# Gate scoring: a two-slot SBUF ring for the transposed chunks, SBUF-to-SBUF stores into the resident chunk tensor, and a new order of work within each engine's step

A Trainium2 kernel in raw Bass, reviewed for correctness before it was run.

## The reference

~~~python
import numpy as np
import jax
import jax.numpy as jnp
def _softmax(x, axis=-1):
    return jax.nn.softmax(x, axis=axis)
def _gelu(x):
    return jax.nn.gelu(x, approximate=True)
def _silu(x):
    return jax.nn.silu(x)
def _sigmoid(x):
    return jax.nn.sigmoid(x)
def _layernorm(x, axis=-1, eps=1e-05):
    m = jnp.mean(x, axis=axis, keepdims=True)
    v = jnp.var(x, axis=axis, keepdims=True)
    return (x - m) / jnp.sqrt(v + eps)
def _scatter_add(tgt, idx, src, axis=0):
    return tgt.at[idx].add(src)
def _segment_sum(src, seg, n):
    return jax.ops.segment_sum(src, seg, n)
kernel_name = 'mk_lm_tower_d1_tok_ids768_r4_8e33c2'
def setup_inputs(seed: int=0):
    np.random.seed(seed)
    _w = jnp.asarray
    def _rec_inputs():
        import jax
        import jax.numpy as jnp
        _rk = jax.random.key(seed)
        x = jax.random.randint(jax.random.fold_in(_rk, 1), (64, 256), 0, 12564, jnp.int32)
        return x
    x = _rec_inputs()
    def _L0_tok_setup():
        import jax, jax.numpy as jnp
        import numpy as np
        QMAX = 127.0
        key = jax.random.key(seed)
        k1, k2, k3 = jax.random.split(key, 3)
        vocab, d = (50257, 192)
        B, S = (8, 512)
        x = jax.random.randint(k1, (B, S), 0, vocab, dtype=jnp.int64)
        weight = jax.random.normal(k2, (vocab, d), dtype=jnp.float32)
        weight_scale = jax.random.uniform(k3, (1,), dtype=jnp.float32, minval=0.01, maxval=1.0)
        return {'x': x, 'weight': weight, 'weight_scale': weight_scale}
    _L0_tok_all = _L0_tok_setup()
    _L0_tok_in = {k: v for k, v in _L0_tok_all.items() if k in ('weight', 'weight_scale')}
    del _L0_tok_all
    def _L0_attn_setup():
        import jax, jax.numpy as jnp
        import numpy as np
        NUM_HEADS = 12
        def _l2_dist(Q):
            sq = jnp.sum(Q * Q, axis=-1)
            d2 = sq[..., :, None] + sq[..., None, :] - 2.0 * jnp.einsum('bhnd,bhmd->bhnm', Q, Q)
            d2 = jnp.maximum(d2, 0.0)
            return jnp.where(d2 > 0, jnp.sqrt(jnp.where(d2 > 0, d2, 1.0)), 0.0)
        key = jax.random.key(seed)
        k1, k2, k3 = jax.random.split(key, 3)
        B, N, E = (8, 256, 192)
        x = jax.random.normal(k1, (B, N, E), dtype=jnp.float32)
        W_qkv = jax.random.normal(k2, (2 * E, E), dtype=jnp.float32) * E ** (-0.5)
        W_out = jax.random.normal(k3, (E, E), dtype=jnp.float32) * E ** (-0.5)
        b_out = jnp.zeros((E,), dtype=jnp.float32)
        return {'x': x, 'W_qkv': W_qkv, 'W_out': W_out, 'b_out': b_out}
    _L0_attn_all = _L0_attn_setup()
    _L0_attn_in = {k: v for k, v in _L0_attn_all.items() if k in ('W_qkv', 'W_out', 'b_out')}
    del _L0_attn_all
    def _L0_ffn_setup():
        import math
        import jax, jax.numpy as jnp
        import numpy as np
        B, L, D = (8, 1024, 192)
        E = 16
        TOP_K = 2
        F_EXP = 4 * D
        F_SH = F_EXP * 2 // 4
        key = jax.random.key(seed)
        ks = jax.random.split(key, 8)
        s = lambda fan_in: 1.0 / math.sqrt(fan_in)
        return {'hidden_states': jax.random.normal(ks[0], (B, L, D), jnp.float32), 'gate_weight': jax.random.uniform(ks[1], (E, D), jnp.float32, -s(D), s(D)), 'Wg': jax.random.uniform(ks[2], (E, F_EXP, D), jnp.float32, -s(D), s(D)), 'Wu': jax.random.uniform(ks[3], (E, F_EXP, D), jnp.float32, -s(D), s(D)), 'Wd': jax.random.uniform(ks[4], (E, D, F_EXP), jnp.float32, -s(F_EXP), s(F_EXP)), 'Ws_g': jax.random.uniform(ks[5], (F_SH, D), jnp.float32, -s(D), s(D)), 'Ws_u': jax.random.uniform(ks[6], (F_SH, D), jnp.float32, -s(D), s(D)), 'Ws_d': jax.random.uniform(ks[7], (D, F_SH), jnp.float32, -s(F_SH), s(F_SH))}
    _L0_ffn_all = _L0_ffn_setup()
    _L0_ffn_in = {k: v for k, v in _L0_ffn_all.items() if k in ('gate_weight', 'Wg', 'Wu', 'Wd', 'Ws_g', 'Ws_u', 'Ws_d')}
    del _L0_ffn_all
    return {'x': x, 'L0_tok_weight': _L0_tok_in['weight'], 'L0_tok_weight_scale': _L0_tok_in['weight_scale'], 'L0_attn_W_qkv': _L0_attn_in['W_qkv'], 'L0_attn_W_out': _L0_attn_in['W_out'], 'L0_attn_b_out': _L0_attn_in['b_out'], 'L0_ffn_gate_weight': _L0_ffn_in['gate_weight'], 'L0_ffn_Wg': _L0_ffn_in['Wg'], 'L0_ffn_Wu': _L0_ffn_in['Wu'], 'L0_ffn_Wd': _L0_ffn_in['Wd'], 'L0_ffn_Ws_g': _L0_ffn_in['Ws_g'], 'L0_ffn_Ws_u': _L0_ffn_in['Ws_u'], 'L0_ffn_Ws_d': _L0_ffn_in['Ws_d']}
def reference(x, L0_tok_weight, L0_tok_weight_scale, L0_attn_W_qkv, L0_attn_W_out, L0_attn_b_out, L0_ffn_gate_weight, L0_ffn_Wg, L0_ffn_Wu, L0_ffn_Wd, L0_ffn_Ws_g, L0_ffn_Ws_u, L0_ffn_Ws_d):
    import jax
    import jax.numpy as jnp
    def _L0_tok_ref(x, weight, weight_scale):
        import jax, jax.numpy as jnp
        import numpy as np
        QMAX = 127.0
        w = jnp.round(jnp.clip(weight / weight_scale, -QMAX, QMAX))
        out = jnp.take(w, x, axis=0) * weight_scale
        return out.astype(jnp.float32)
    def _L0_attn_ref(x, W_qkv, W_out, b_out):
        import jax, jax.numpy as jnp
        import numpy as np
        NUM_HEADS = 12
        def _l2_dist(Q):
            sq = jnp.sum(Q * Q, axis=-1)
            d2 = sq[..., :, None] + sq[..., None, :] - 2.0 * jnp.einsum('bhnd,bhmd->bhnm', Q, Q)
            d2 = jnp.maximum(d2, 0.0)
            return jnp.where(d2 > 0, jnp.sqrt(jnp.where(d2 > 0, d2, 1.0)), 0.0)
        B, N, E = x.shape
        H = NUM_HEADS
        D = E // H
        scale = D ** (-0.5)
        qkv = x @ W_qkv.T
        qk, v = jnp.split(qkv, 2, axis=-1)
        Q = qk.reshape(B, N, H, D).transpose(0, 2, 1, 3)
        V = v.reshape(B, N, H, D).transpose(0, 2, 1, 3)
        dist = _l2_dist(Q)
        attn = jax.nn.softmax(-dist * scale, axis=-1)
        out = jnp.einsum('bhnm,bhmd->bhnd', attn, V)
        out = out.transpose(0, 2, 1, 3).reshape(B, N, E)
        return out @ W_out.T + b_out
    def _L0_ffn_ref(hidden_states, gate_weight, Wg, Wu, Wd, Ws_g, Ws_u, Ws_d):
        import math
        import jax, jax.numpy as jnp
        import numpy as np
        B, L, D = (8, 1024, 192)
        E = 16
        TOP_K = 2
        F_EXP = 4 * D
        F_SH = F_EXP * 2 // 4
        b, l, d = hidden_states.shape
        n = b * l
        x = hidden_states.reshape(n, d)
        scores = jax.nn.sigmoid(x @ gate_weight.T)
        capacity = math.ceil(n / E * TOP_K)
        topk_score, topk_ids = jax.lax.top_k(scores.T, capacity)
        xg = x[topk_ids]
        gate = jax.nn.silu(jnp.einsum('ecd,efd->ecf', xg, Wg))
        up = jnp.einsum('ecd,efd->ecf', xg, Wu)
        out = jnp.einsum('ecf,edf->ecd', gate * up, Wd)
        out = out * topk_score[..., None]
        y = jnp.zeros((n, d), x.dtype).at[topk_ids.reshape(-1)].add(out.reshape(-1, d))
        y = y.reshape(b, l, d)
        shared = jax.nn.silu(hidden_states @ Ws_g.T) * (hidden_states @ Ws_u.T) @ Ws_d.T
        return y + shared
    h = _L0_tok_ref(x, L0_tok_weight, L0_tok_weight_scale)
    h = h + _L0_attn_ref(_layernorm(h, axis=-1), L0_attn_W_qkv, L0_attn_W_out, L0_attn_b_out)
    h = h + _L0_ffn_ref(_layernorm(h, axis=-1), L0_ffn_gate_weight, L0_ffn_Wg, L0_ffn_Wu, L0_ffn_Wd, L0_ffn_Ws_g, L0_ffn_Ws_u, L0_ffn_Ws_d)
    return h
_drawn_inputs = setup_inputs
def setup_inputs(seed=0):
    import zlib
    import numpy as np
    out = dict(_drawn_inputs(seed))
    spreads = {'L0_attn_b_out': (0.0, 0.1)}
    factors = {}
    for name, (base, spread) in spreads.items():
        noise = np.random.default_rng([zlib.crc32(name.encode()), seed]).standard_normal(out[name].shape)
        drawn = base * np.exp(spread * noise) if base else spread * noise
        out[name] = jnp.asarray(drawn.astype(out[name].dtype))
    for name, factor in factors.items():
        out[name] = (out[name] * factor).astype(out[name].dtype)
    return out
~~~

## The kernel before

This version passed the check below.

Parts that the change does not touch are left out, as marked.

~~~python
from contextlib import ExitStack
import numpy as np
import concourse.bass as bass
from concourse import mybir
ALU = mybir.AluOpType
ACT = mybir.ActivationFunctionType
AX = mybir.AxisListType
F32 = mybir.dt.float32
F16 = mybir.dt.float16
I32 = mybir.dt.int32
U32 = mybir.dt.uint32
P = 128
D = 192
REST = D - P
HEADS = 12
HD = D // HEADS
SEQ = 256
STEPS = SEQ // P
PACK = 3 * P
SPLIT = 64.0
CHUNKS = ((0, 0), (1, 1), (2, 0), (3, 1), (0, 2))
EPS = 1e-5
QMAX = 127.0
ROUND = 1.5 * 2.0 ** 23
VROW = HEADS * (HD + 1)
GROUP = 4
# ... lines 27 to 57 left out
class Mem:
# ... lines 59 to 70 left out
    def sb(self, name, shape, dt):
        return self.ctx.enter_context(self.nc.sbuf_tensor(f"{self.name}_{name}", shape, dt))
    def ps(self, name, shape, dt):
        return self.ctx.enter_context(self.nc.psum_tensor(f"{self.name}_{name}", shape, dt))
    def bank(self, name, dt=F32):
        return self.ps(name, [P, 2048 // (4 if dt == F32 else 2)], dt)
    def sem(self, name):
        self.used.append(self.nc.alloc_semaphore(name=f"{self.name}_{name}"))
        return self.used[-1]
    def sems(self, name, n):
        return [self.sem(f"{name}{i}") for i in range(n)]
    def block(self):
        return self.ctx.enter_context(self.nc.Block())
def make_constants(nc, top, ws_dram, x_dram, dims):
    NT = dims["NT"]
# ... lines 86 to 126 left out
def make_stacks(nc, k, name, jobs):
    tiles = jobs
    with Mem(nc, name) as m:
        nat = m.sb("nat", [P, 2, D], F32)
        parts = m.sb("parts", [P, 2, 4 * P], F16)
        turned = [m.bank(f"turned{i}", F16)[:, 0:4 * P].rearrange("p (c n) -> p c n", c=4) for i in range(2)]
        loaded = m.sems("loaded", 2)
        hi_done, lo_done, twice, turned_done, kept = (m.sem(x) for x in ("hi", "lo", "twice", "turned_done", "kept"))
        block = m.block()
        @block.sync
        def _(sp):
            for i, (src, n, dst) in enumerate(tiles):
                need(sp, lo_done, i - 1)
                sp.dma_start(nat[0:n, i % 2, :], src).then_inc(loaded[i % 2], 16)
        @block.scalar
        def _(act):
            for i, (src, n, dst) in enumerate(tiles):
                act.wait_ge(loaded[i % 2], 16 * (i // 2 + 1))
                need(act, turned_done, i - 1)
# ... lines 146 to 148 left out
        def _(dve):
            for i, (src, n, dst) in enumerate(tiles):
                dve.wait_ge(hi_done, i + 1)
                nc.vector.scalar_tensor_tensor(out=parts[0:n, i % 2, 2 * P:2 * P + D], in0=nat[0:n, i % 2, :],
                                               scalar=SPLIT, in1=parts[0:n, i % 2, 0:D], op0=ALU.mult,
                                               op1=ALU.subtract).then_inc(lo_done, 1)
                dve.wait_ge(turned_done, i + 1)
                block_of = turned[i % 2][:, :, 0:n]
                if len(dst.shape) == 4:
                    block_of = block_of.rearrange("p c (a b) -> p c a b", b=dst.shape[3])
                nc.vector.tensor_copy(dst, block_of).then_inc(kept, 1)
        @block.gpsimd
        def _(pool):
            for i, (src, n, dst) in enumerate(tiles):
                pool.wait_ge(lo_done, i + 1)
                for c in (0, 2 * P):
# ... lines 165 to 167 left out
        def _(pe):
            for i, (src, n, dst) in enumerate(tiles):
                pe.wait_ge(twice, i + 1)
                need(pe, kept, i - 1)
# ... lines 172 to 182 left out
def embed_and_project(nc, k, dims, emb, b_out, wqkv, stack_dram, v_dram, h_dram):
    NB = dims["NB"]
    with Mem(nc, "emb") as m:
# ... lines 186 to 196 left out
        pack = m.sb("pack", [P, 2, STEPS, PACK], F16)
        chunks = m.sb("chunks", [P, 2, 3, SEQ], F16)
        bias = m.sb("bias", [P, D], F32)
        wide_picks = m.sb("wide_picks", [P, 2, HEADS, HD], F32)
# ... lines 201 to 210 left out
        (bias_in, quarters, set_up, h0_done, scaled, clipped, rounded, hb_done, stat_done, aggr_done, std_done, rstd_done,
         xn_done, hi_done, lo_done, turned, chunks_done, q_mm, v_mm, qhi_done, qlo_done, qsq_done, v_done,
         s_mm, shi_done, slo_done) = (m.sem(x) for x in (
             "bias_in", "quarters", "set_up", "h0_done", "scaled", "clipped", "rounded", "hb_done", "stat_done", "aggr_done",
             "std_done", "rstd_done", "xn_done", "hi_done", "lo_done", "turned", "chunks_done", "q_mm",
             "v_mm", "qhi_done", "qlo_done", "qsq_done", "v_done", "s_mm", "shi_done", "slo_done"))
        got = m.sems("got", 2)
        h_out, v_out, stack_out = m.sems("h_out", 2), m.sems("v_out", 2), m.sems("stack_out", 2)
        inv = 1.0 / SPLIT
        WRITES = 3
# ... lines 221 to 317 left out
        def _(act):
# ... lines 319 to 345 left out
            def keep_chunks(t):
                if t.live(NB):
                    a = t.slot(2)
                    act.wait_ge(turned, t.times(1, 1))
                    need(act, v_mm, t.times(1, -1))
                    nc.scalar.copy(chunks[:, a], chunk_ps[:, 0:3]).then_inc(chunks_done, 1)
            def split(t):
                if t.live(NB):
                    a = t.slot(2)
                    act.wait_ge(xn_done, t.times(1, 1))
                    need(act, turned, t.times(1, -1))
                    nc.scalar.copy(pack[:, a, :, 0:D], xn[:, a]).then_inc(hi_done, 1)
            def keep_squares(t):
                if t.live(NB):
                    a = t.slot(2)
                    act.wait_ge(s_mm, t.times(1, 1))
                    nc.scalar.copy(s_parts[:, a, 0, :], s_ps[a]).then_inc(shi_done, 1)
            def step(i):
                deviations(i.back(1))
# ... lines 365 to 371 left out
        def _(pe):
            pe.wait_ge(set_up, 2)
            def step(i):
                t = i.back(3)
                if t.live(NB):
# ... lines 377 to 379 left out
                    for half, n in ((0, P), (1, REST)):
                        for c, (w, x) in enumerate(CHUNKS):
                            last = pe.matmul(q_ps[a][0:n, half, :], wqkv[:, w, half * P:half * P + n], chunks[:, a, x, :],
                                             start=c == 0, stop=c == len(CHUNKS) - 1)
                    last.then_inc(q_mm, 1)
                    need(pe, v_done, t.times(1, -1))
                    for s in range(STEPS):
                        for c, (w, x) in enumerate(CHUNKS):
                            last = pe.matmul(v_ps[a][:, s, :], chunks[:, a, x, s * P:(s + 1) * P], wqkv[:, w, D:2 * D],
                                             start=c == 0, stop=c == len(CHUNKS) - 1)
                    last.then_inc(v_mm, 1)
                t = i.back(2)
# ... lines 392 to 435 left out
def attention(nc, k, dims, w_out, mv, stack_dram, v_dram, h_dram, h1_dram):
    NB, group = dims["NB"], dims["group"]
    R = 2 * group
    lag, out, turned_at, post = R - 1, R, R + 1, R + 2
    inv = 1.0 / SPLIT
    W = 3 * P
    with Mem(nc, "att") as m:
# ... lines 443 to 450 left out
        pack = m.sb("pack", [P, STEPS, PACK], F16)
        chunks = m.sb("chunks", [P, 3, SEQ], F16)
        hb = m.sb("hb", [P, 2, STEPS, D], F32)
        h1 = m.sb("h1", [P, 2, STEPS, D], F32)
        stats = m.sb("stats", [P, STEPS, 6], F32)
        d_ps = [m.bank(f"d_ps{i}") for i in range(3)]
        t_ps = m.bank("t_ps")[:].rearrange("p (h n) -> p h n", n=P)
        o_ps = m.ps("o_ps", [P, 4, SEQ], F32)
        x_ps = m.bank("x_ps")
        c_ps = m.bank("c_ps", F16)[:].rearrange("p (c n) -> p c n", n=SEQ)
        (set_up, dist_mm, clamped, rooted, exped, turned, e10_done, pv_done, o_done, ot_done, recip_done, att_done,
         hi_done, lo_done, xt_done, chunks_done, wo_done, h1_done, stat_done, aggr_done, apart) = (m.sem(x) for x in (
# ... lines 463 to 465 left out
        padded = m.sem("padded")
        stack_in, v_in, hb_in, h1_out = (m.sems(x, 2) for x in ("stack_in", "v_in", "hb_in", "h1_out"))
        LOADS = 8
        block = m.block()
# ... lines 470 to 492 left out
        def _(sp):
            sp.wait_ge(set_up, 8)
            sp.wait_ge(padded, 1)
            def load(t):
# ... lines 497 to 505 left out
                for part in range(2):
                    for copy in range(2):
                        at_row = (2 * part + copy) * HD
                        sp.dma_start(flat(fixed[at_row:at_row + HD, a]),
                                     rows[part * HD:(part + 1) * HD, :]).then_inc(stack_in[a], 16)
# ... lines 511 to 535 left out
        def _(pe):
            def distances(i, heads):
# ... lines 538 to 540 left out
                for h in heads:
                    if h == 0:
                        pe.wait_ge(stack_in[a], i.use(2, 16 * LOADS, 16 * LOADS))
                    need(pe, clamped, i.times(HEADS, h - 2))
                    pe.matmul(d_ps[h % 3][:, 0:SEQ], fixed[:, a, h, 0:P], moving[:, a, h, :], start=True, stop=True)
                    pe.matmul(d_ps[h % 3][:, SEQ:W], fixed[:, a, h, P:SEQ], moving[:, a, h, P:SEQ],
                              start=True, stop=True).then_inc(dist_mm, 1)
            def turn(v, g):
# ... lines 549 to 586 left out
            def turn_pack(r):
                if r.live(NB):
                    pe.wait_ge(lo_done, r.times(1, 1))
                    need(pe, chunks_done, r.times(1, 0))
                    for s in range(STEPS):
                        for c in range(3):
                            last = pe.transpose(c_ps[:, c, s * P:(s + 1) * P], pack[:, s, c * P:(c + 1) * P], k["eye16"][:])
                    last.then_inc(xt_done, 1)
            def project(r):
                if r.live(NB):
# ... lines 597 to 601 left out
                    for s in range(STEPS):
                        for c, (w, x) in enumerate(CHUNKS):
                            last = pe.matmul(x_ps[:, s * D:(s + 1) * D], chunks[:, x, s * P:(s + 1) * P], w_out[:, w, :],
                                             start=c == 0, stop=c == len(CHUNKS) - 1)
                    last.then_inc(wo_done, 1)
            def step(i):
# ... lines 608 to 627 left out
        def _(dve):
            nc.vector.memset(vals[:, :, STEPS * VROW:], 0.0).then_inc(padded, 1)
            def clamp(i, heads):
                if not i.live(NB):
                    return
                for h in heads:
                    dve.wait_ge(dist_mm, i.times(HEADS, h + 1))
                    if h == 0:
                        need(dve, pv_done, i.times(3, 3 - 3 * R))
                    nc.vector.tensor_scalar(dist[i.slot(R)][:, h, :], d_ps[h % 3][:, 0:W], 0.0, None,
                                            ALU.min).then_inc(clamped, 1)
            def keep_turned(v, g):
# ... lines 640 to 699 left out
        def _(act):
# ... lines 701 to 715 left out
            def keep_chunks(r):
                if r.live(NB):
                    act.wait_ge(xt_done, r.times(1, 1))
                    need(act, wo_done, r.times(1, 0))
                    nc.scalar.copy(chunks[:], c_ps[:, 0:3, :]).then_inc(chunks_done, 1)
            def keep_out(v):
                if v.live(NB):
                    act.wait_ge(pv_done, v.times(3, 3))
                    need(act, ot_done, v.times(2, 0))
                    nc.scalar.copy(o_sb[:], o_ps[:, 0:3, :]).then_inc(o_done, 1)
            def step(i):
                bulk(i, 0)
# ... lines 728 to 733 left out
TILES = 4
BLOCK = TILES * P
class FeedForward:
    def __init__(self, nc, m, nf, y_done, turns=True):
        self.nc, self.nf, self.y_done = nc, nf, y_done
        self.silu = m.sb("silu", [P, 2, BLOCK], F32)
        self.h_hi = m.sb("h_hi", [P, 3, BLOCK], F16)
        self.h_lo = m.sb("h_lo", [P, 3, BLOCK], F16)
        if turns:
            self.chunks = m.sb("chunks", [P, 2, 3, BLOCK], F16)
            self.c_ps = m.ps("c_ps", [P, 4, BLOCK], F16)
        self.g_ps, self.u_ps, self.h_ps = m.bank("g_ps"), m.bank("u_ps"), m.bank("h_ps")
        self.y_ps = m.ps("y_ps", [P, 2, 512], F32)
# ... lines 747 to 751 left out
    def turn(self, pe, b, n, rows, eye):
        if b.live(n):
            need(pe, self.chunks_done, b.times(1, 0))
            for t in range(TILES):
                for c in range(3):
                    last = pe.transpose(self.c_ps[:, c, t * P:(t + 1) * P], rows(b, t)[:, c * P:(c + 1) * P], eye[:])
            last.then_inc(self.turned, 1)
    def gate_up(self, pe, b, n, f, wg, wu, chunks):
        if not b.live(n):
            return
        nf = self.nf
        need(pe, self.silu_done, b.times(nf, f))
        for ps, w, done in ((self.g_ps, wg, self.g_mm), (self.u_ps, wu, self.u_mm)):
            if ps is self.u_ps:
                need(pe, self.h_done, b.times(nf, f))
            for c, (s, x) in enumerate(CHUNKS):
                last = pe.matmul(ps[:], w[:, s, f * P:(f + 1) * P], chunks[:, x, :],
                                 start=c == 0, stop=c == len(CHUNKS) - 1)
            last.then_inc(done, 1)
    def down(self, pe, b, n, f, wd):
# ... lines 772 to 776 left out
        for t in range(TILES):
            cols = slice(t * P, (t + 1) * P)
            for c, (h, part) in enumerate(((self.h_hi, 0), (self.h_hi, 1), (self.h_lo, 0))):
                last = pe.matmul(self.y_tile(t), h[:, f % 3, cols], wd[:, f, part, :],
                                 start=f == 0 and c == 0 and t % 2 == 0, stop=f == self.nf - 1 and c == 2,
                                 skip_group_check=True)
        last.then_inc(self.down_mm, 1)
    def keep_chunks(self, act, b, n):
        if b.live(n):
            act.wait_ge(self.turned, b.times(1, 1))
            need(act, self.u_mm, b.times(self.nf, -self.nf))
            self.nc.scalar.copy(self.chunks[:, b.slot(2)], self.c_ps[:, 0:3, :]).then_inc(self.chunks_done, 1)
    def activate(self, act, b, n, f):
        if not b.live(n):
# ... lines 791 to 796 left out
        need(act, self.down_mm, b.times(nf, f - 2))
        self.nc.scalar.copy(self.h_hi[:, f % 3], self.h_ps[:]).then_inc(self.hi_done, 1)
    def hidden(self, dve, b, n, f):
        if not b.live(n):
# ... lines 801 to 805 left out
        self.nc.vector.scalar_tensor_tensor(out=self.h_ps[:], in0=self.u_ps[:], scalar=1.0 / SPLIT, in1=self.silu[:, s],
                                            op0=ALU.mult, op1=ALU.mult).then_inc(self.h_done, 1)
    def rest(self, dve, b, n, f):
        if b.live(n):
            nf = self.nf
            dve.wait_ge(self.hi_done, b.times(nf, f + 1))
            need(dve, self.down_mm, b.times(nf, f - 2))
            self.nc.vector.tensor_tensor(self.h_lo[:, f % 3], self.h_ps[:], self.h_hi[:, f % 3],
                                         ALU.subtract).then_inc(self.lo_done, 1)
def make_down(nc, k, name, src, wd, nf):
    with Mem(nc, name) as m:
        nat = m.sb("nat", [P, 2, nf * P], F32)
        parts = m.sb("parts", [P, 2, 2, nf * P], F16)
        turned = [m.bank(f"turned{i}", F16)[:, 0:2 * D].rearrange("p (c n) -> p c n", c=2) for i in range(2)]
        loaded, hi_done, lo_done, turned_done, kept = (m.sem(x) for x in ("loaded", "hi", "lo", "turned_done", "kept"))
        halves = ((0, P), (1, REST))
        block = m.block()
        @block.sync
        def _(sp):
            for half, n in halves:
                sp.dma_start(nat[0:n, half], src[half * P:half * P + n, :]).then_inc(loaded, 16)
        @block.scalar
        def _(act):
            act.wait_ge(loaded, 32)
            for half, n in halves:
                nc.scalar.activation(parts[0:n, half, 0], nat[0:n, half], ACT.Copy, scale=SPLIT).then_inc(hi_done, 1)
        @block.vector
        def _(dve):
            for half, n in halves:
                dve.wait_ge(hi_done, half + 1)
                nc.vector.scalar_tensor_tensor(out=parts[0:n, half, 1], in0=nat[0:n, half], scalar=SPLIT,
                                               in1=parts[0:n, half, 0], op0=ALU.mult, op1=ALU.subtract).then_inc(lo_done, 1)
            for f in range(nf):
                dve.wait_ge(turned_done, f + 1)
                nc.vector.tensor_copy(wd[:, f], turned[f % 2]).then_inc(kept, 1)
        @block.tensor
        def _(pe):
            pe.wait_ge(lo_done, 2)
            for f in range(nf):
                need(pe, kept, f - 1)
                for part in range(2):
                    for half, n in halves:
                        last = pe.transpose(turned[f % 2][:, part, half * P:half * P + n],
                                            parts[0:n, half, part, f * P:(f + 1) * P], k["eye16"][0:n, 0:n])
                last.then_inc(turned_done, 1)
def block_rows(dram, b):
    part = dram[BLOCK * b.c:BLOCK * b.c + BLOCK, :] if isinstance(b.turn, int) else dram[bass.ds(b.times(BLOCK), BLOCK), :]
    return part.rearrange("(t p) d -> p t d", p=P)
def block_seqs(dram, b):
    q = BLOCK // SEQ
    part = dram[q * b.c:q * b.c + q] if isinstance(b.turn, int) else dram[bass.ds(b.times(q), q)]
    return part.rearrange("q p s d -> p q (s d)")
def block_of(tensor, b, width=1):
    at = b.times(width)
    return tensor[:, at:at + width] if isinstance(b.turn, int) else tensor[:, bass.ds(at, width)]
def gate_scores(nc, k, dims, gate, mv, chunks, scores, h1_dram, pack_dram):
    NB, NT, E = dims["NB"], dims["NT"], dims["E"]
    NK = NT // TILES
    with Mem(nc, "gates") as m:
        std = m.sb("std", [P, NT], F32)
        rstd = m.sb("rstd", [P, NT], F32)
        mean_rstd = m.sb("mean_rstd", [P, 2, TILES, 2], F32)
        h1 = m.sb("h1", [P, 2, TILES, D], F32)
        xn = m.sb("xn", [P, 2, TILES, D], F32)
        pack = m.sb("pack", [P, 2, TILES, PACK], F16)
        c_ps = [m.bank(f"c_ps{i}", F16)[:].rearrange("p (c n) -> p c n", n=BLOCK) for i in range(2)]
        d_ps = [m.bank(f"d_ps{i}", F16)[:, 0:BLOCK] for i in range(2)]
        l_ps = [m.bank(f"l_ps{i}")[:, 0:TILES * E].rearrange("p (t e) -> p t e", e=E) for i in range(2)]
        (std_done, rstd_done, picked, xn_done, hi_done, lo_done, turned, first_kept, second_kept, logits_mm, logits_done,
         sig_done, score_out) = (m.sem(x) for x in (
             "std", "rstd", "picked", "xn", "hi", "lo", "turned", "first_kept", "second_kept", "logits_mm", "logits",
             "sig", "score_out"))
        h1_in, pack_out = m.sems("h1_in", 2), m.sems("pack_out", 2)
        block = m.block()
        LAG, PERIOD = 3, 2
        @block.sync
        def _(sp):
            def step(i):
                t = i.back(-1)
                if t.live(NK):
                    need(sp, xn_done, t.times(1, -1))
                    sp.dma_start(h1[:, t.slot(2)].rearrange("p (q s) d -> p q (s d)", s=STEPS),
                                 block_seqs(h1_dram, t)).then_inc(h1_in[t.slot(2)], 16)
                t = i.back(1)
                if t.live(NK):
                    sp.wait_ge(lo_done, t.times(1, 1))
                    sp.dma_start(block_rows(pack_dram[:, 0:PACK // 2], t),
                                 pack[:, t.slot(2)].bitcast(U32)).then_inc(pack_out[t.slot(2)], 16)
            run_steps(sp, NK, 1, LAG, PERIOD, step)
            sp.wait_ge(sig_done, 1)
            for t in range(0, NT, TILES):
                sp.dma_start(pack_dram[t * P:(t + TILES) * P, PACK // 2:PACK // 2 + E].rearrange("(t p) c -> p t c", p=P),
                             scores[:, t:t + TILES, :].bitcast(U32)).then_inc(score_out, 16)
            sp.wait_ge(score_out, 16 * (NT // TILES))
            for a in range(2):
                sp.wait_ge(pack_out[a], 16 * ((NK - a + 1) // 2))
        @block.vector
        def _(dve):
            dve.wait_ge(std_done, 1)
            nc.vector.reciprocal(rstd[:], std[:]).then_inc(rstd_done, 1)
            dve.wait_ge(rstd_done, 1)
            def step(i):
                b = i.back(2)
                if b.live(NK):
                    dve.wait_ge(turned, b.times(1, 1))
                    nc.vector.tensor_copy(block_of(chunks, b)[:, 0, 2, :], d_ps[b.slot(2)]).then_inc(second_kept, 1)
                if i.live(NK):
                    a = i.slot(2)
                    need(dve, xn_done, i.times(1, -1))
                    nc.vector.tensor_copy(mean_rstd[:, a, :, 0], block_of(mv, i, TILES)[:, :, 0])
                    nc.vector.tensor_copy(mean_rstd[:, a, :, 1], block_of(rstd, i, TILES)).then_inc(picked, 1)
                    dve.wait_ge(picked, i.times(1, 1))
                    dve.wait_ge(h1_in[a], i.use(2, 16, 16))
                    need(dve, lo_done, i.times(1, -1))
                    for t in range(TILES):
                        last = nc.vector.tensor_scalar(xn[:, a, t, :], h1[:, a, t, :], mean_rstd[:, a, t, 0:1],
                                                       mean_rstd[:, a, t, 1:2], ALU.subtract, ALU.mult)
                    last.then_inc(xn_done, 1)
                b = i.back(3)
                if b.live(NK):
                    dve.wait_ge(logits_mm, b.times(1, 1))
                    nc.vector.tensor_scalar(block_of(scores, b, TILES), l_ps[b.slot(2)], 1.0 / SPLIT, None,
                                            ALU.mult).then_inc(logits_done, 1)
            run_steps(dve, NK, 0, LAG, PERIOD, step)
        @block.scalar
        def _(act):
            nc.scalar.activation(std[:], mv[:, :, 1], ACT.Sqrt, bias=k["eps"][:]).then_inc(std_done, 1)
            def step(i):
                b = i.back(2)
                if b.live(NK):
                    act.wait_ge(turned, b.times(1, 1))
                    nc.scalar.copy(block_of(chunks, b)[:, 0, 0:2, :], c_ps[b.slot(2)]).then_inc(first_kept, 1)
                t = i.back(1)
                if t.live(NK):
                    a = t.slot(2)
                    act.wait_ge(xn_done, t.times(1, 1))
                    need(act, turned, t.times(1, -1))
                    need(act, pack_out[a], t.use(2, 16))
                    nc.scalar.copy(pack[:, a, :, 0:D], xn[:, a]).then_inc(hi_done, 1)
            run_steps(act, NK, 0, LAG, PERIOD, step)
            act.wait_ge(logits_done, NK)
            nc.scalar.activation(scores[:], scores[:], ACT.Sigmoid).then_inc(sig_done, 1)
        @block.gpsimd
        def _(pool):
            def step(i):
                t = i.back(1)
                if t.live(NK):
                    a = t.slot(2)
                    pool.wait_ge(hi_done, t.times(1, 1))
                    nc.gpsimd.tensor_tensor(pack[:, a, :, D:2 * P], xn[:, a, :, P:D], pack[:, a, :, P:D], ALU.subtract)
                    nc.gpsimd.tensor_tensor(pack[:, a, :, 2 * P:PACK], xn[:, a, :, 0:P], pack[:, a, :, 0:P],
                                            ALU.subtract).then_inc(lo_done, 1)
            run_steps(pool, NK, 0, LAG, PERIOD, step)
        @block.tensor
        def _(pe):
            def step(i):
                b = i.back(3)
                if b.live(NK):
                    pe.wait_ge(first_kept, b.times(1, 1))
                    pe.wait_ge(second_kept, b.times(1, 1))
                    need(pe, logits_done, b.times(1, -1))
                    for t in range(TILES):
                        for c, (s, x) in enumerate(CHUNKS):
                            last = pe.matmul(l_ps[b.slot(2)][:, t, :], block_of(chunks, b)[:, 0, x, t * P:(t + 1) * P],
                                             gate[:, s, :], start=c == 0, stop=c == len(CHUNKS) - 1)
                    last.then_inc(logits_mm, 1)
                b = i.back(2)
                if b.live(NK):
                    a = b.slot(2)
                    pe.wait_ge(lo_done, b.times(1, 1))
                    need(pe, first_kept, b.times(1, -1))
                    need(pe, second_kept, b.times(1, -1))
                    for t in range(TILES):
                        for c in range(3):
                            cols = slice(t * P, (t + 1) * P)
                            last = pe.transpose(c_ps[a][:, c, cols] if c < 2 else d_ps[a][:, cols],
                                                pack[:, a, t, c * P:(c + 1) * P], k["eye16"][:])
                    last.then_inc(turned, 1)
            run_steps(pe, NK, 0, LAG, PERIOD, step)
BITS = 30
def shared_expert(nc, k, dims, w, chunks, scores, found, side, same, h1_dram, out_dram):
    NB, NT, E, cap = dims["NB"], dims["NT"], dims["E"], dims["cap"]
    NK = NT // TILES
    G = NT * E // P
    SUB = P // E
    nf = dims["FS"] // P
    inv = 1.0 / SPLIT
    PERIOD = 6
    assert NK >= BITS and nf == 3 and G % 4 == 0 and (NK - 1) // PERIOD * PERIOD <= BITS
    with Mem(nc, "shared") as m:
        out_done = m.sem("out")
        ff = FeedForward(nc, m, nf, out_done, turns=False)
        h1 = m.sb("h1", [P, 3, TILES, D], F32)
        out = m.sb("out", [P, 2, TILES, D], F32)
        mask = m.sb("mask", [P, G, P], F16)
        tiled_eye = m.sb("tiled_eye", [E, SUB, E], F32)
        count = m.sb("count", [P, 2], F32)
        bit, next_bit = (m.sb(x, [P, 1], F32) for x in ("bit", "next_bit"))
        delta, candidate, next_int = (m.sb(x, [P, 1], I32) for x in ("delta", "candidate", "next_int"))
        turn_ps = [m.bank(f"turn{i}") for i in range(2)]
        small = m.bank("small")
        (sided, side_done, same_mm, same_done, counted, halved, count_mm, delta_done, found_done, candidate_done,
         moved) = (m.sem(x) for x in (
             "sided", "side_done", "same_mm", "same_done", "counted", "halved", "count_mm", "delta_done", "found_done",
             "candidate_done", "moved"))
        h1_in, base_out = m.sems("h1_in", 3), m.sems("base_out", 2)
        block = m.block()
        @block.sync
        def _(sp):
            def step(i):
                if i.live(NK):
                    need(sp, out_done, i.times(1, -2))
                    sp.dma_start(h1[:, i.slot(3)].rearrange("p (q s) d -> p q (s d)", s=STEPS),
                                 block_seqs(h1_dram, i)).then_inc(h1_in[i.slot(3)], 16)
                t = i.back(1)
                if t.live(NK):
                    sp.wait_ge(out_done, t.times(1, 1))
                    sp.dma_start(block_rows(out_dram, t), out[:, t.slot(2)]).then_inc(base_out[t.slot(2)], 16)
            run_steps(sp, NK, 0, 1, PERIOD, step)
            for a in range(2):
                sp.wait_ge(base_out[a], 16 * ((NK - a + 1) // 2))
        @block.vector
        def _(dve):
            nc.vector.memset(found[:], 0)
            nc.vector.memset(candidate[:], 1 << (BITS - 1)).then_inc(candidate_done, 1)
            nc.vector.memset(bit[:], 2.0 ** (BITS - 1)).then_inc(moved, 1)
            nc.vector.tensor_copy(tiled_eye[:], k["eye32"][0:E, None, 0:E].to_broadcast([E, SUB, E])).then_inc(same_done, 1)
            for g in range(0, G, 4):
                dve.wait_ge(sided, g // 4 + 1)
                nc.vector.tensor_copy(side[:, g:g + 4, :].rearrange("p g n -> p (g n)"), turn_ps[g // 4 % 2][:]).then_inc(side_done, 1)
            dve.wait_ge(same_mm, 1)
            nc.vector.tensor_copy(same[:], small[:, 0:P]).then_inc(same_done, 1)
            dve.wait_ge(side_done, G // 4)
            def compare(i, half):
                if i.live(BITS):
                    if half == 0:
                        dve.wait_ge(candidate_done, i.times(1, 1))
                        need(dve, count_mm, i.times(1, 0))
                    part = slice(half * G // 2, (half + 1) * G // 2)
                    nc.vector.tensor_scalar(mask[:, part], side[:, part], candidate[:].bitcast(F32), None, ALU.is_ge, ALU.add,
                                            accum_out=count[:, half:half + 1]).then_inc(counted, 1)
            def halve(i):
                if i.live(BITS):
                    dve.wait_ge(moved, i.times(1, 1))
# ... lines 1050 to 1062 left out
            def add(b):
                if b.live(NK):
                    dve.wait_ge(ff.down_mm, b.times(nf, nf))
                    need(dve, base_out[b.slot(2)], b.use(2, 16))
                    dve.wait_ge(h1_in[b.slot(3)], b.use(3, 16, 16))
                    for half in range(2):
                        two = slice(2 * half, 2 * half + 2)
# ... lines 1070 to 1093 left out
        def _(pe):
# ... lines 1095 to 1110 left out
            def step(i):
                b = i.back(1)
                for f in range(nf):
                    if i.live(NK):
                        ff.gate_up(pe, i, NK, f, w["sg"], w["su"], block_of(chunks, i)[:, 0])
                    ff.down(pe, i if f else b, NK, f - 1 if f else nf - 1, w["sd"])
                    if f == 0:
                        total(b)
            run_steps(pe, NK, 0, 1, PERIOD, step)
def choose_tokens(nc, k, dims, found, side, same, counts, before, upto):
    NT, E, cap = dims["NT"], dims["E"], dims["cap"]
    SUB = P // E
    G = NT // SUB
    PER = 8
    with Mem(nc, "choose") as m:
# ... lines 1126 to 1144 left out
        WN = 512 // E
        NW = -(-NT // WN)
        EW = 512 // P
# ... lines 1148 to 1196 left out
        def _(act):
            for n in range(2 * -(-G // PER)):
                which, g = n % 2, n // 2 * PER
                groups = min(PER, G - g)
                act.wait_ge(back, n + 1)
                nc.scalar.copy((above_t, equal_t)[which][:, g * SUB:(g + groups) * SUB, :].rearrange("p t e -> p (t e)"),
                               turn_ps[n % 2][:].bitcast(F16)[:, 0:groups * P]).then_inc(kept, 1)
        @block.tensor
# ... lines 1205 to 1237 left out
def experts(nc, k, dims, counts, before, upto, wg_dram, wu_dram, wd_dram, pack_dram, out_dram):
    NT, E, cap = dims["NT"], dims["E"], dims["cap"]
    nf = dims["F"] // P
    per = cap // BLOCK
    n = E * per
    ZT = cap // P
    inv = 1.0 / SPLIT
    ROW = PACK // 2 + E
    assert per == 4 and nf == 6 and cap <= 2048 and NT <= P
    PERIOD = 2 * per
    LEAD = per - 1
    pieces = {q: [p for p in range(nf) if p * per // nf == q] for q in range(per)}
    jobs, order = {}, {}
    for q in range(per):
        if (q - LEAD) % per == per - 2:
            jobs[q] = {1: ("rows", 0), 3: ("rows", 1), 5: ("rows", 2), 7: ("rows", 3), 9: ("ids", 0),
                       10: ("first", pieces[q][0]), 11: ("second", pieces[q][0])}
            assert len(pieces[q]) == 1
        else:
            places = ((2, 4), (8, 10))
            jobs[q] = {place: (kind, p) for p, at in zip(pieces[q], places)
                       for place, kind in zip(at, ("first", "second"))}
        for place in sorted(jobs[q]):
            order[q, place] = len(order)
    SHARES = len(order)
    IDS_AT = order[(LEAD + per - 2) % per, 9]
    with Mem(nc, "experts") as m:
# ... lines 1265 to 1284 left out
        (w_hi, w_lo, w_twice, w_first, w_second, kept, set_up, nat_in, limits_done, reach_done, past_done,
         own_done, rows_mm, earlier_done, ids_mm, score_done, apart) = (m.sem(x) for x in (
             "w_hi", "w_lo", "w_twice", "w_first", "w_second", "kept", "set_up", "nat_in",
             "limits", "reach", "past", "own", "rows_mm", "earlier", "ids_mm", "score", "apart"))
        got, added = m.sems("got", 2), m.sems("added", 2)
        halves = ((0, P), (1, REST))
        block = m.block()
# ... lines 1292 to 1306 left out
        def _(sp):
            def load(t):
                if t.live(n) and t.slot(per) == 0:
                    need(sp, w_lo, t.use(per, nf, 0))
                    e = t.c // per if isinstance(t.turn, int) else expert(t)
                    for j, w in enumerate((wg_dram, wu_dram)):
                        sp.dma_start(nat[:, j], w[e].rearrange("(f p) d -> p f d", p=P)).then_inc(nat_in, 16)
                    for half, rows_n in halves:
# ... lines 1315 to 1358 left out
        def _(act):
            def split(i, which):
                t = i.back(-LEAD)
                if not t.live(n) or which >= len(pieces[t.slot(per)]):
                    return
                p = pieces[t.slot(per)][which]
# ... lines 1365 to 1385 left out
        def _(dve):
# ... lines 1387 to 1389 left out
            def split(i, which):
                t = i.back(-LEAD)
                if not t.live(n) or which >= len(pieces[t.slot(per)]):
                    return
                p = pieces[t.slot(per)][which]
# ... lines 1395 to 1479 left out
        def _(pe):
# ... lines 1481 to 1509 left out
            def step(i):
# ... lines 1511 to 1517 left out
                for f in range(nf):
                    ff.gate_up(pe, b, n, f, wg[:, parity], wu[:, parity], ff.chunks[:, b.slot(2)])
                    at(2 * f)
                    if f == 0:
# ... lines 1522 to 1530 left out
def language_model_block(nc, x, emb, ws, wqkv, w_out, b_out, gate, wg, wu, wd, ws_g, ws_u, ws_d, out):
    NT = x.shape[0]
    T = NT * P
    NB = T // SEQ
    E, F = wg.shape[0], wg.shape[1]
    FS = ws_g.shape[0]
    dims = dict(NT=NT, NB=NB, E=E, F=F, FS=FS, cap=T * 2 // E, group=GROUP)
    stack_dram = nc.dram_tensor("stack", [NB, 2 * HD + 2, HEADS * SEQ], F16).ap()
    v_dram = nc.dram_tensor("values", [NB, P, STEPS, VROW], F32).ap()
    h_dram = nc.dram_tensor("h", [NB, P, STEPS, D], F32).ap()
    h1_dram = nc.dram_tensor("h1", [NB, P, STEPS, D], F32).ap()
    pack_dram = nc.dram_tensor("packs", [T, PACK // 2 + E], U32).ap()
    with Mem(nc, "top") as top:
# ... lines 1544 to 1554 left out
        with Mem(nc, "rest") as rest:
            counts = rest.sb("counts", [P, E, P], F16)
            before, upto = rest.sb("before", [P, E], F32), rest.sb("upto", [P, E], F32)
            with Mem(nc, "third") as m:
                found, side, same = m.sb("found", [P, 1], I32), m.sb("side", [P, NT * E // P, P], F32), m.sb("same", [P, P], F32)
                with Mem(nc, "network") as n:
                    scores = n.sb("scores", [P, NT, E], F32)
                    chunks = n.sb("chunks", [P, NT // TILES, 3, BLOCK], F16)
                    w = dict(gate=n.sb("gate", [P, 4, E], F16), sg=n.sb("sg", [P, 4, FS], F16),
                             su=n.sb("su", [P, 4, FS], F16), sd=n.sb("sd", [P, FS // P, 2, D], F16))
                    make_stacks(nc, k, "gate_weights", row_jobs(gate, E, w["gate"]) + row_jobs(ws_g, FS, w["sg"])
                                + row_jobs(ws_u, FS, w["su"]))
                    make_down(nc, k, "down_weights", ws_d, w["sd"], FS // P)
                    gate_scores(nc, k, dims, w["gate"], mv, chunks, scores, h1_dram, pack_dram)
                    shared_expert(nc, k, dims, w, chunks, scores, found, side, same, h1_dram, out)
                choose_tokens(nc, k, dims, found, side, same, counts, before, upto)
            experts(nc, k, dims, counts, before, upto, wg, wu, wd, pack_dram, out)
def kernel(**inputs):
# ... lines 1573 to 1581 left out
    for name in names:
# ... lines 1583 to 1586 left out
        args.append(nc.dram_tensor(f"in_{name}", a.shape, mybir.dt.from_np(a.dtype), kind="ExternalInput").ap())
    tokens, d = inputs["x"].shape, inputs["L0_tok_weight"].shape[1]
    out = nc.dram_tensor("out", (tokens[0] * tokens[1], d), mybir.dt.float32, kind="ExternalOutput").ap()
# ... lines 1590 to 1593 left out
~~~

## The change

The gate phase now keeps the transposed activations of the current blocks in a two-slot `ring`, so that ScalarE, VectorE and TensorE use fixed addresses where they used register-held offsets into `chunks`. The sync engine copies each finished slot to its place in `chunks`, where the shared expert reads it later. Within a step, TensorE now transposes the newer block before it computes the older block's logits. VectorE and ScalarE evacuate the transposes after their work that feeds the other engines.

~~~diff
--- before.py
+++ after.py
@@ -867,16 +867,17 @@
         mean_rstd = m.sb("mean_rstd", [P, 2, TILES, 2], F32)
         h1 = m.sb("h1", [P, 2, TILES, D], F32)
         xn = m.sb("xn", [P, 2, TILES, D], F32)
         pack = m.sb("pack", [P, 2, TILES, PACK], F16)
+        ring = m.sb("ring", [P, 2, 3, BLOCK], F16)
         c_ps = [m.bank(f"c_ps{i}", F16)[:].rearrange("p (c n) -> p c n", n=BLOCK) for i in range(2)]
         d_ps = [m.bank(f"d_ps{i}", F16)[:, 0:BLOCK] for i in range(2)]
         l_ps = [m.bank(f"l_ps{i}")[:, 0:TILES * E].rearrange("p (t e) -> p t e", e=E) for i in range(2)]
         (std_done, rstd_done, picked, xn_done, hi_done, lo_done, turned, first_kept, second_kept, logits_mm, logits_done,
          sig_done, score_out) = (m.sem(x) for x in (
              "std", "rstd", "picked", "xn", "hi", "lo", "turned", "first_kept", "second_kept", "logits_mm", "logits",
              "sig", "score_out"))
-        h1_in, pack_out = m.sems("h1_in", 2), m.sems("pack_out", 2)
+        h1_in, pack_out, stored = m.sems("h1_in", 2), m.sems("pack_out", 2), m.sems("stored", 2)
         block = m.block()
         LAG, PERIOD = 3, 2
         @block.sync
         def _(sp):
@@ -890,26 +891,28 @@
                 if t.live(NK):
                     sp.wait_ge(lo_done, t.times(1, 1))
                     sp.dma_start(block_rows(pack_dram[:, 0:PACK // 2], t),
                                  pack[:, t.slot(2)].bitcast(U32)).then_inc(pack_out[t.slot(2)], 16)
+                t = i.back(2)
+                if t.live(NK):
+                    sp.wait_ge(first_kept, t.times(1, 1))
+                    sp.wait_ge(second_kept, t.times(1, 1))
+                    sp.dma_start(block_of(chunks, t)[:, 0], ring[:, t.slot(2)]).then_inc(stored[t.slot(2)], 16)
             run_steps(sp, NK, 1, LAG, PERIOD, step)
             sp.wait_ge(sig_done, 1)
             for t in range(0, NT, TILES):
                 sp.dma_start(pack_dram[t * P:(t + TILES) * P, PACK // 2:PACK // 2 + E].rearrange("(t p) c -> p t c", p=P),
                              scores[:, t:t + TILES, :].bitcast(U32)).then_inc(score_out, 16)
             sp.wait_ge(score_out, 16 * (NT // TILES))
             for a in range(2):
                 sp.wait_ge(pack_out[a], 16 * ((NK - a + 1) // 2))
+                sp.wait_ge(stored[a], 16 * ((NK - a + 1) // 2))
         @block.vector
         def _(dve):
             dve.wait_ge(std_done, 1)
             nc.vector.reciprocal(rstd[:], std[:]).then_inc(rstd_done, 1)
             dve.wait_ge(rstd_done, 1)
             def step(i):
-                b = i.back(2)
-                if b.live(NK):
-                    dve.wait_ge(turned, b.times(1, 1))
-                    nc.vector.tensor_copy(block_of(chunks, b)[:, 0, 2, :], d_ps[b.slot(2)]).then_inc(second_kept, 1)
                 if i.live(NK):
                     a = i.slot(2)
                     need(dve, xn_done, i.times(1, -1))
                     nc.vector.tensor_copy(mean_rstd[:, a, :, 0], block_of(mv, i, TILES)[:, :, 0])
@@ -925,24 +928,32 @@
                 if b.live(NK):
                     dve.wait_ge(logits_mm, b.times(1, 1))
                     nc.vector.tensor_scalar(block_of(scores, b, TILES), l_ps[b.slot(2)], 1.0 / SPLIT, None,
                                             ALU.mult).then_inc(logits_done, 1)
+                b = i.back(2)
+                if b.live(NK):
+                    dve.wait_ge(turned, b.times(1, 1))
+                    need(dve, logits_mm, b.times(1, -1))
+                    need(dve, stored[b.slot(2)], b.use(2, 16))
+                    nc.vector.tensor_copy(ring[:, b.slot(2), 2, :], d_ps[b.slot(2)]).then_inc(second_kept, 1)
             run_steps(dve, NK, 0, LAG, PERIOD, step)
         @block.scalar
         def _(act):
             nc.scalar.activation(std[:], mv[:, :, 1], ACT.Sqrt, bias=k["eps"][:]).then_inc(std_done, 1)
             def step(i):
-                b = i.back(2)
-                if b.live(NK):
-                    act.wait_ge(turned, b.times(1, 1))
-                    nc.scalar.copy(block_of(chunks, b)[:, 0, 0:2, :], c_ps[b.slot(2)]).then_inc(first_kept, 1)
                 t = i.back(1)
                 if t.live(NK):
                     a = t.slot(2)
                     act.wait_ge(xn_done, t.times(1, 1))
                     need(act, turned, t.times(1, -1))
                     need(act, pack_out[a], t.use(2, 16))
                     nc.scalar.copy(pack[:, a, :, 0:D], xn[:, a]).then_inc(hi_done, 1)
+                b = i.back(2)
+                if b.live(NK):
+                    act.wait_ge(turned, b.times(1, 1))
+                    need(act, logits_mm, b.times(1, -1))
+                    need(act, stored[b.slot(2)], b.use(2, 16))
+                    nc.scalar.copy(ring[:, b.slot(2), 0:2, :], c_ps[b.slot(2)]).then_inc(first_kept, 1)
             run_steps(act, NK, 0, LAG, PERIOD, step)
             act.wait_ge(logits_done, NK)
             nc.scalar.activation(scores[:], scores[:], ACT.Sigmoid).then_inc(sig_done, 1)
         @block.gpsimd
@@ -958,18 +969,8 @@
             run_steps(pool, NK, 0, LAG, PERIOD, step)
         @block.tensor
         def _(pe):
             def step(i):
-                b = i.back(3)
-                if b.live(NK):
-                    pe.wait_ge(first_kept, b.times(1, 1))
-                    pe.wait_ge(second_kept, b.times(1, 1))
-                    need(pe, logits_done, b.times(1, -1))
-                    for t in range(TILES):
-                        for c, (s, x) in enumerate(CHUNKS):
-                            last = pe.matmul(l_ps[b.slot(2)][:, t, :], block_of(chunks, b)[:, 0, x, t * P:(t + 1) * P],
-                                             gate[:, s, :], start=c == 0, stop=c == len(CHUNKS) - 1)
-                    last.then_inc(logits_mm, 1)
                 b = i.back(2)
                 if b.live(NK):
                     a = b.slot(2)
                     pe.wait_ge(lo_done, b.times(1, 1))
@@ -980,8 +981,18 @@
                             cols = slice(t * P, (t + 1) * P)
                             last = pe.transpose(c_ps[a][:, c, cols] if c < 2 else d_ps[a][:, cols],
                                                 pack[:, a, t, c * P:(c + 1) * P], k["eye16"][:])
                     last.then_inc(turned, 1)
+                b = i.back(3)
+                if b.live(NK):
+                    pe.wait_ge(first_kept, b.times(1, 1))
+                    pe.wait_ge(second_kept, b.times(1, 1))
+                    need(pe, logits_done, b.times(1, -1))
+                    for t in range(TILES):
+                        for c, (s, x) in enumerate(CHUNKS):
+                            last = pe.matmul(l_ps[b.slot(2)][:, t, :], ring[:, b.slot(2), x, t * P:(t + 1) * P],
+                                             gate[:, s, :], start=c == 0, stop=c == len(CHUNKS) - 1)
+                    last.then_inc(logits_mm, 1)
             run_steps(pe, NK, 0, LAG, PERIOD, step)
 BITS = 30
 def shared_expert(nc, k, dims, w, chunks, scores, found, side, same, h1_dram, out_dram):
     NB, NT, E, cap = dims["NB"], dims["NT"], dims["E"], dims["cap"]
~~~

## The check

The check is the build for the chip, then a run in the instruction-level simulator with its race detector on. The run must end, and the outputs must be finite and agree with the reference within bounds. The ways it can end:

A. it passes
B. a data race: two accesses to the same memory (SBUF, PSUM or DRAM) that nothing orders, a PSUM bank conflict among them
C. a semaphore race: a wait that different increments can meet, or an increment or clear that is not ordered with a wait and can change what the wait sees
D. deadlock or hang: instructions wait on each other for ever, whether the build finds the cycle, the simulator stops, or the run times out
E. NaN or inf turns up in an output or on the way
F. wrong values: finite, but they differ from the reference by more than the check allows
G. a read of memory that was never written or still holds another tile's data, or an access out of bounds
H. the build refuses the kernel: no space, an operand or instruction that the hardware rules do not allow, or a check of the builder such as low-precision accumulation
I. the chip stops the program with an error

## The review, before the run

Sizes: T = 16384, NT = 128, NK = 32 blocks of 512 tokens. The helpers `need`, `run_steps`, `live` and `use` are not shown. Their meaning is taken from uses that already passed, such as `need(act, pack_out[a], t.use(2, 16))`.

**`ring`, write to read.** ScalarE writes columns 0:2 of a slot and VectorE writes column 2. TensorE's logits wait for `first_kept` and `second_kept` at b+1, and the store on the sync queue waits for the same two counts. Together the copies cover all 3 × 512 columns, and twelve 128 × 128 transposes fill their sources, so nothing unwritten is read.

**`ring`, reuse.** Block b overwrites the slot of b-2. Both writers have `need(..., logits_mm, b.times(1, -1))`, which means blocks 0..b-2 have been multiplied. Both also have `need(..., stored[b.slot(2)], b.use(2, 16))`, which is 16·(b//2), all earlier stores from that slot. For b = 2 this gives `logits_mm` ≥ 1 and `stored[0]` ≥ 16. For b = 0 and 1 the values are at most zero. Both readers are covered.

**`stored` semaphores.** There is one per slot. The store of block b is issued only after both writers passed their wait on the store of b-2, so two DMAs never fill one semaphore at once. The final waits are 16·((32-a+1)//2) = 256 for each slot, matching 16 stores of 16. They stand before the block ends, so `shared_expert` sees complete `chunks`, just as `pack_out` protects `pack_dram`.

**Deadlock over the new order.** At step i:
- TensorE turns i-2, needing `lo_done` from step i-1 and the copies of i-4 from step i-2. It then computes the logits of i-3, needing the copies of i-3 from step i-1 and `logits_done` through i-5.
- VectorE normalises i, needing h1 loaded at sync step i-1 and `lo_done` of i-2. It takes the logits of i-3, made at TensorE step i, and then copies i-2, turned at TensorE step i.
- ScalarE splits i-1, needing `xn` from step i-1 and the turn of i-3. It then copies i-2.
- Sync loads i+1, stores the pack of i-1 and stores the ring slot of i-2, which waits on the step-i copies.

VectorE and ScalarE depend on TensorE within the same step, but TensorE depends only on their earlier steps. The sync queue's stall on the copies of i-2 holds back only the load for i+2. The load for i+1 was issued at the start of that step. No cycle appears.

**Drain trips.** The sync step now reaches `i.back(2)`. LAG is 3, so the last store falls at i = 33, inside the range that `back(3)` on the other engines already needs. PERIOD is 2, so the slots stay static.

**PSUM.** `c_ps`, `d_ps` and `l_ps` take two banks each, six in all, as before. TensorE rewrites `c_ps`/`d_ps` only after the copies of b-2, and `l_ps` only after `logits_done` covers b-2. Opposite slots lie in different banks, so swapping TensorE's order brings no collision.

**`pack`, `xn`, `h1`, `mean_rstd`.** Their guards are unchanged and do not depend on the order within a step.

**Space.** `ring` adds 2·3·512·2 = 6144 bytes per partition. The gate phase's own tensors come to about 25.7 KB. The shared expert needs about 30 KB above the same `network` allocations, so this phase does not set the peak.

**Shapes and numerics.** The store moves [128, 3, 512] fp16 on both sides, 3072 contiguous bytes per partition with no cast, which suits HWDGE. The matmul takes the same operand values in the same order.

**Least trusted place.** `sp.dma_start(block_of(chunks, t)[:, 0], ring[:, t.slot(2)])` has an SBUF destination with a register-held offset in the loop. The dynamic DMA offsets visible elsewhere are on DRAM. The Trainium skill's DMA page ("DMA: Bandwidth & Descriptors") says SBUF is entry 0 of the DGE address table, so an offset from it is plausible. The offset is a free-dimension step of 1536 elements with partitions in dim 0, so it also keeps the partition rule. The indexing form already worked for compute operands.

Chances: A 0.88, B 0.02, C 0.01, D 0.02, E 0.005, F 0.015, G 0.01, H 0.035, I 0.005.

Forecast: A

## The result

The version passed the check.

## Which parts matter

Each of these was run through the same check:

- the change without its part at lines 934 to 945 (from `b = i.back(2)`) of the kernel before: read memory that it had not written, or went out of bounds ("RuntimeError: Attempt to read data for sbuf tensor gates_ring (id: 83) accessed memory that's potentially conflicting with /   - att_dist6 (line 72, ")
- the change without its part at lines 962 to 984 (from `b = i.back(3)`) of the kernel before: read memory that it had not written, or went out of bounds ("RuntimeError: Attempt to read data for sbuf tensor network_chunks (id: 68) accessed memory that's potentially conflicting with /   - att_fixed (line 72, ")

## Why

The change adds one buffer, `ring`, between the evacuation copies and two readers. One reader is TensorE's logits. The other is a DMA that stores the slot into `chunks`. Each pair of accesses is ordered by a wait in the code.

**Ring filled before it is read.** ScalarE writes columns 0:2 with `nc.scalar.copy(ring[:, b.slot(2), 0:2, :], c_ps[b.slot(2)])` and VectorE writes column 2. TensorE and the sync queue each wait for both `first_kept` and `second_kept` at `times(1, 1)`.

The first run decides here. Without the ScalarE part, ScalarE still wrote two of the three columns into `chunks` and still incremented `first_kept`, so the counts came out right but the ring was incomplete. The simulator refused a read of `gates_ring`, whose bytes overlapped `att_dist6`. The message shown does not say whether TensorE or the store read first.

**TensorE must read the ring.** The second run left the TensorE part out, so the logits still read `block_of(chunks, b)`. In the new version only the store fills `chunks`, and TensorE waits for the copies, not for `stored`. The read of `network_chunks` failed, overlapping `att_fixed`. The semaphores `first_kept` and `second_kept` therefore vouch for the data in `ring` and no longer for `chunks`, so the logits had to move with the writers or wait for the store.

**Slot reuse against the store.** Both writers have `need(..., stored[b.slot(2)], b.use(2, 16))`. For block 2 this is 16 on `stored[0]`, the store of block 0. On ScalarE no other wait inside the trips covers completion of that DMA. Dropping it would let a copy overwrite a slot still being read (not run). Because the next store into a slot's semaphore comes after these waits, no two stores share a semaphore in flight.

**Slot reuse against the logits.** `need(..., logits_mm, b.times(1, -1))` asks for blocks 0 to b-2. On VectorE it adds nothing. In the same step the engine has already waited for block i-3, a count of i-2, and the guard on block i-2 asks for i-3. On ScalarE the wait on `turned` also points the same way, because TensorE issues the logits of b-2 one step before it turns b. The guard states the rule directly; a version without it was not run.

**Handover to the shared expert.** With 32 blocks each slot gets 16 stores, a count of 256, and `sp.wait_ge(stored[a], 16 * ((NK - a + 1) // 2))` asks for exactly that. Omitting it was not run.

**No cycle.** In one step TensorE turns block i-2 and then multiplies block i-3. Those instructions wait for copies of i-4 and of i-3, which belong to earlier steps of VectorE and ScalarE. Those engines then wait for TensorE's work of the same step. The sync queue's new wait comes after it has issued the load of block i+1, so VectorE's normalisation of the next block is not held behind it.

**Numbers.** The values and the order of accumulation are unchanged; only the stationary operand's address moved.

The evidence does not settle which guards are strictly needed, nor whether the new order within steps matters for correctness. The helper bodies are not printed, so the values given for `use` and `times` are read from their call sites.

## On a chip

No run on a chip is shown, so the store into `chunks` at a register-held SBUF offset is confirmed only by the build and the simulator. The code keeps its offset a multiple of 3072 bytes with the partitions in dim 0, which fits the element-alignment and partition rules of the skill's SBUF and DMA pages. Whether the ring makes the phase faster rests on nothing shown.

## The review in hindsight

The forecast was right. The deciding step was to treat the ring as having two independent readers and find a wait for each: `logits_mm` for TensorE and the per-slot `stored` semaphores for the DMA, with 256 counted on both sides of the final wait. The check that all three columns are written before either reader starts matches the first run, which failed once ScalarE's columns were missing.

The step-by-step table of which block each engine handles closed the deadlock suspicion, and it agrees with the code. The sentence after it is too narrow: the sync queue's stall on the copies of i-2 also holds back the pack store of block i, which follows in the same queue, and not just the load for i+2. That closes no cycle.

The place named as least trusted, the DMA with a dynamic SBUF destination, held in the build and the simulator.

One small omission is real. The review lists the `logits_mm` guards beside the `stored` guards as equals. VectorE's `logits_mm` guard is already implied by its wait on the logits earlier in the same step, while ScalarE's `stored` guard has no substitute inside the trips.

## What to carry to other kernels

When a staging buffer is put in front of a resident tensor, the "copied" semaphores no longer vouch for the resident tensor. Every reader of the resident tensor that relied on them must move to the staging buffer, or must wait for the store instead; the run with the old logits read shows this. Check too that every writer moved: a writer left on the old address still increments its semaphore, so the counts look right while part of the buffer is unwritten. Give the DMA that drains the buffer one semaphore per slot, and before rewriting that slot wait for 16 per store issued from it so far, and check the slot's other readers as well.
